# A change to a kernel

A Trainium2 kernel in Tile for eight cores. Each change is traced through the code before it is run; then its result is given, and at the end why.

## The inputs

From the reference program:

~~~python
kernel_name = 'mk_conv_preact_d2_conv_nchw64_d5a6e7'
~~~

The reference program's inputs, by name, type and shape, before any split over the cores:

~~~text
x: bfloat16 [8, 64, 256, 256]
L0_conv_w_LL: bfloat16 [64, 64]
L0_conv_b_LL: bfloat16 [64]
L0_conv_w_LH: bfloat16 [64, 64]
L0_conv_b_LH: bfloat16 [64]
L0_conv_w_HL: bfloat16 [64, 64]
L0_conv_b_HL: bfloat16 [64]
L0_conv_w_HH: bfloat16 [64, 64]
L0_conv_b_HH: bfloat16 [64]
L1_conv_weights1: bfloat16 [64, 64, 32, 32]
L1_conv_weights2: bfloat16 [64, 64, 32, 32]
~~~

## The kernel

This version passes the check below.

~~~python
import math
import ml_dtypes
import numpy as np
from concourse import bass, mybir
from concourse.libnrt import ArmIdentity
from concourse.kernels.custom_comms.operand import get_peer_info
_CORES = ("core_a", "core_b", "hbm")
_RANK_ARM = {a.logical: a for a in (ArmIdentity(k, n=128) for k in range(128))}
BF = mybir.dt.bfloat16
F32 = mybir.dt.float32
ALU = mybir.AluOpType
ACT = mybir.ActivationFunctionType
NB = 8
XR = 6
def input_shard_spec():
    return {
        "x": (None, None, _CORES, None),
        "L1_conv_weights1": (None, None, None, _CORES),
        "L1_conv_weights2": (None, None, None, _CORES),
    }
def _tables():
    n = np.arange(256)
    end = (n == 0) | (n == 255)
    eps_n = np.where(end, 1.0, 2.0)
    low = np.arange(32)
    kk = np.concatenate([low, 224 + low])
    eps_k = np.where((kk == 0) | (kk == 255), 1.0, 2.0)
    cos_l = np.cos(np.pi * n[:, None] * low[None, :] / 255.0)
    cos_k = np.cos(np.pi * n[:, None] * kk[None, :] / 255.0)
    dwf = eps_n[:, None] * cos_l
    dw = np.stack([dwf, dwf[n ^ 1]], 1).reshape(2, 128, 64).transpose(1, 0, 2)
    b01 = np.stack([dwf[0::2].sum(0), dwf[1::2].sum(0)])
    b3 = np.concatenate([-b01.sum(0, keepdims=True), b01]).reshape(3, 8, 4).transpose(0, 2, 1)
    b3 = np.repeat(b3[:, :, :, None], 16, 3).reshape(3, 512).astype(np.float32)
    dh = (eps_n[:, None] * cos_k).reshape(128, 2, 64)
    ck = (cos_k * eps_k[None, :]).T.reshape(2, 2, 16, 128, 2).transpose(1, 0, 2, 4, 3)
    cl = (cos_l * np.where(low == 0, 1.0, 2.0)[None, :]).T
    bf = ml_dtypes.bfloat16
    sgn = np.array([1.0, -1.0])
    mix = np.zeros((2, 64, 2, 2, 2, 64), np.float32)
    bc = np.zeros((4, 2, 3), np.float32)
    for s2 in range(2):
        for a in range(2):
            for eh in range(2):
                for ew in range(2):
                    mix[s2, :, a, eh, ew, :] = 0.25 * sgn[s2 * eh] * sgn[a * ew] * np.eye(64)
                    bc[2 * a + s2, eh, 1 + ew] = 0.5 * sgn[s2 * eh] * sgn[a * ew]
    w1 = np.zeros((128, 774), np.float32)
    w1[:, 0:512] = mix.reshape(128, 512)
    w1[:, 512:640] = np.eye(128)
    w1[:4, 640:646] = bc.reshape(4, 6)
    w2 = np.zeros((128, 640), np.float32)
    w1[:, 646:774] = dw.reshape(128, 128)
    w2[:, 0:128] = dh.reshape(128, 128)
    w2[:64, 128:384] = ck.reshape(64, 256)
    w2[:32, 384:640] = cl
    f = np.zeros((128, 132), np.float32)
    p = np.arange(128)
    f[:, 0:128] = ((p[:, None] % 64) // 2 == (p[None, :] % 64) // 2)
    for q in range(128):
        if q % 32 < 16:
            f[q, 128 + q % 2] = 1.0 / 32.0
            f[q, 130 + q % 2] = 1.0 / (32.0 * 4096.0)
    dc = np.zeros((8, 128, 1), np.float32)
    dc[0, :64, 0] = 510.0 * 510.0
    return w1.astype(bf), w2.astype(bf), f, dc, b3
def kernel(tc, ins, outs):
    nc = tc.nc
    out = outs[0]
    x = ins["x"]
    pid = nc.partition_id()
    t_w1, t_w2, t_f, t_dc, t_b3 = _tables()
    d_w1 = nc.inline_tensor(t_w1, name="tab_w1")
    d_w2 = nc.inline_tensor(t_w2, name="tab_w2")
    d_f = nc.inline_tensor(t_f, name="tab_f")
    d_b3 = nc.inline_tensor(t_b3, name="tab_b3")
    d_dc = nc.inline_tensor(t_dc, name="tab_dc")
    with (
        tc.tile_pool(name="cst", bufs=1) as cst,
        tc.tile_pool(name="wk", bufs=2) as wk,
        tc.tile_pool(name="one", bufs=1) as one,
        tc.tile_pool(name="pb", bufs=2, space=bass.MemoryType.PSUM) as pb,
        tc.tile_pool(name="ps", bufs=2, space=bass.MemoryType.PSUM) as ps,
    ):
        w1t = cst.tile([128, 774], BF, name="w1t")
        w2t = cst.tile([128, 640], BF, name="w2t")
        fc = cst.tile([128, 132], F32, name="fc")
        dcm = cst.tile([128, 1], F32, name="dcm")
        wl1 = cst.tile([128, 64, 128], BF, name="wl1")
        wm = cst.tile([128, 2, 128], F32, name="wm")
        wsum = cst.tile([128, 128], F32, name="wsum")
        bconst = cst.tile([128, 2], F32, name="bconst")
        wn = cst.tile([128, 2, 64], BF, name="wn")
        eps_t = cst.tile([128, 1], F32, name="eps_t")
        b4 = cst.tile([4, 64], BF, name="b4")
        csrc = cst.tile([1, 64], BF, name="csrc")
        cdst = cst.tile([8, NB, 64], BF, name="cdst")
        xb = [cst.tile([128, 16, 256], BF, name=f"xb{i}") for i in range(XR)]
        slots_d = cst.tile([128, 3, 4096], BF, name="slots_d")
        slots_x = [cst.tile([128, 4, 4096], BF, name=f"slots_x{i}") for i in range(2)]
        sg = [cst.tile([128, 2, 128], F32, name=f"sg{i}") for i in range(2)]
        yr = [cst.tile([128, 4, 2, 64], BF, name=f"yr{i}") for i in range(4)]
        b3 = cst.tile([3, 512], F32, name="b3")
        bc3 = cst.tile([3, 128], F32, name="bc3")
        mr3 = [cst.tile([128, 3], F32, name=f"mr3{i}") for i in range(2)]
        gall = [cst.tile([128, 16, 2, 64], BF, name=f"gall{i}") for i in range(3)]
        tz = [cst.tile([128, 64, 2, 2], BF, name=f"tz{i}") for i in range(2)]
        acc = [cst.tile([128, 2, 8], F32, name=f"acc{i}") for i in range(2)]
        mix = w1t[:, 0:512].rearrange("p (a e f) -> p a e f", a=2, e=2)
        idb = w1t[:, 512:640]
        bcf = w1t[0:4, 640:646].rearrange("p (h d) -> p h d", h=2)
        dw = w1t[:, 646:774].rearrange("p (c l) -> p c l", c=2)
        dh = w2t[:, 0:128].rearrange("p (d k) -> p d k", d=2)
        ck = w2t[0:64, 128:384].rearrange("p (d u) -> p d u", d=2)
        cl = w2t[:, 384:640]
        gm = fc[:, 0:128]
        wmode = wl1
        def load_x(b, n=1):
            t = xb[b % XR]
            s = 16 // n
            for j in range(n):
                for d in range(2):
                    nc.sync.dma_start(
                        out=t[64 * d : 64 * d + 64, s * j : s * j + s],
                        in_=x[b].rearrange("c (u d) w -> d c u w", d=2)[d][:, s * j : s * j + s],
                    )
        nc.gpsimd.memset(eps_t[:], 1e-5)
        warm = cst.tile([128, 1], F32, name="warm")
        nc.scalar.activation(out=warm[:], in_=eps_t[:], func=ACT.Sqrt)
        load_x(0, 2)
        for s, nm in enumerate("LL LH HL HH".split()):
            nc.gpsimd.dma_start(out=wn[64 * (s % 2) : 64 * (s % 2) + 64, s // 2], in_=ins["L0_conv_w_" + nm][:, :])
            nc.gpsimd.dma_start(out=b4[s : s + 1, :], in_=ins["L0_conv_b_" + nm][:].rearrange("(p o) -> p o", p=1))
        nc.gpsimd.dma_start(out=dcm[:], in_=d_dc[bass.ds(pid, 1), :, :].rearrange("r p o -> p (r o)"))
        nc.sync.dma_start(out=fc[:], in_=d_f[:, :])
        nc.sync.dma_start(out=w1t[:], in_=d_w1[:, :])
        nc.sync.dma_start(out=b3[:], in_=d_b3[:, :])
        load_x(1, 2)
        nc.sync.dma_start(out=w2t[:], in_=d_w2[:, :])
        def behind(ap):
            nc.sync.keepalive_nop([nc.sync.lower_ap(ap)])
        raw = [xb[XR - 2], xb[XR - 1]]
        prev = w2t[:]
        for o in range(2):
            for h, nm in enumerate(("L1_conv_weights1", "L1_conv_weights2")):
                behind(prev)
                prev = raw[o][64 * h : 64 * h + 64]
                nc.sync.dma_start(out=prev, in_=ins[nm][:, 32 * o : 32 * o + 32].rearrange("i o k l -> i o (k l)"))
        for b in range(2, XR - 2):
            for d in range(2):
                behind(prev)
                prev = xb[b][64 * d : 64 * d + 64]
                nc.sync.dma_start(out=prev, in_=x[b].rearrange("c (u d) w -> d c u w", d=2)[d])
        for i in range(2):
            nc.gpsimd.memset(tz[i][:], 0.0)
            nc.gpsimd.memset(acc[i][:], 0.0)
            nc.gpsimd.memset(mr3[i][:], 0.0)
        nc.gpsimd.memset(csrc[:], 0.0)
        for i in range(3):
            nc.vector.memset(gall[i][:], 0.0)
        recv = [t[:] for t in (slots_d, *slots_x, *sg, *yr, *gall, cdst)]
        with (
            tc.collective(replica_groups=[list(range(8))], shared_outs=recv, sems=10 * NB) as cc,
            tc.manual_schedule(engines={mybir.EngineType.PE, mybir.EngineType.DVE, mybir.EngineType.Activation, mybir.EngineType.Pool, mybir.EngineType.SP}),
        ):
            e1, e2, ey, e3, ec, ls, pd0, pd1, px0, px1 = (cc.sems[i * NB : (i + 1) * NB] for i in range(10))
            flight = []
            def stats_send(st, b, which, sem):
                pst = ps.tile([128, 512], F32, name="sm")
                nc.tensor.matmul(pst[0:2, 0:128], lhsT=st[:], rhs=gm, start=True, stop=True)
                so = wk.tile([2, 128], F32, name=f"so{which}")
                nc.vector.tensor_copy(out=so[:], in_=pst[0:2, 0:128])
                q = 32 * (b % 4)
                dst = sg[which][q : q + 16, b // 4, :]
                n = cc.remote_dma_broadcast_einops(dst, so[:], remote_sem=sem, repeat="R p f -> S (R p) f")
                cc.wait_inc(sem, n, acquire=[dst])
            def stats_recv(b, which):
                q = 32 * (b % 4)
                pst = ps.tile([128, 512], F32, name="sm")
                sel = fc[q : q + 16, 128 + 2 * which : 130 + 2 * which]
                nc.tensor.matmul(pst[:, 0:2], lhsT=sg[which][q : q + 16, b // 4, :], rhs=sel, start=True, stop=True)
                ms = wk.tile([128, 2], F32, name=f"ms{which}")
                nc.vector.tensor_copy(out=ms[:], in_=pst[:, 0:2])
                r = wk.tile([128, 1], F32, name=f"r{which}")
                nc.vector.scalar_tensor_tensor(out=r[:], in0=ms[:, 0:1], scalar=ms[:, 0:1], in1=ms[:, 1:2], op0=ALU.mult, op1=ALU.subtract)
                nc.vector.tensor_scalar(out=r[:], in0=r[:], scalar1=0.0, scalar2=None, op0=ALU.min)
                nc.scalar.activation(out=r[:], in_=r[:], func=ACT.Sqrt, bias=eps_t[:], scale=-1.0)
                nc.vector.reciprocal(out=r[:], in_=r[:])
                return ms, r
            def spectrum(b):
                t = xb[b % XR]
                sp = spec[b] = wk.tile([128, 2, 4, 8, 16], BF, name="spec", bufs=3)
                for uh in range(2):
                    xts = []
                    for wc in range(2):
                        xt = one.tile([128, 8, 128], BF, name="xt", bufs=4)
                        xts.append(xt)
                        pt = pb.tile([128, 8, 128], BF, name="pt")
                        for u in range(8):
                            nc.tensor.transpose(pt[:, u], t[:, 8 * uh + u, 128 * wc : 128 * wc + 128], idb)
                        if (uh, wc) == (0, 1):
                            nc.vector.tensor_copy(out=xt[:], in_=pt[:])
                        else:
                            nc.scalar.copy(out=xt[:], in_=pt[:])
                        yield ((0.55, 0, 0.9, 0, 0.55), (0.55, 1.13, 0, 0, 2.0), (0.55, 0, 0.9, 0, 0.55), (0.55, 0, 0.9, 0, 2.0))[2 * uh + wc]
                    pd_ = ps.tile([128, 512], F32, name="sm")
                    pv = pd_[:].rearrange("p (u f) -> p u f", u=8)
                    for u in range(8):
                        for wc in range(2):
                            nc.tensor.matmul(pv[:, u], lhsT=xts[wc][:, u, :], rhs=dw[:, wc], start=wc == 0, stop=wc == 1)
                    for i in range(2):
                        nc.scalar.copy(
                            out=sp[:, i, :, :, 8 * uh : 8 * uh + 8],
                            in_=pd_[:].rearrange("p (u t s j) -> p t j s u", u=8, t=2, s=8)[:, i])
                    if uh == 0:
                        yield (0.7, 0, 0.7, 0, 0.7)
                done_sp[b] = True
                yield (0.7, 0, 0.7, 0)
            def s1(b):
                t = xb[b % XR]
                st6 = wk.tile([128, 8, 6], F32, name="st6")
                for i in range(8):
                    nc.vector.bn_stats(out=st6[:, i, :], in_=t[:, 2 * i : 2 * i + 2, :].rearrange("p u w -> p (u w)"))
                    yield (0, 0.6, 0, 0) if i < 7 else (0.4, 0.7, 0, 0.1)
                st = wk.tile([128, 2], F32, name="st1")
                nc.vector.bn_aggr(out=st[:], in_=st6[:].rearrange("p a b -> p (a b)"))
                nc.vector.scalar_tensor_tensor(out=st[:, 1:2], in0=st[:, 0:1], scalar=st[:, 0:1], in1=st[:, 1:2], op0=ALU.mult, op1=ALU.add)
                stats_send(st, b, 0, e1[b])
            def prep_weights():
                pst = ps.tile([128, 512], F32, name="sm")
                pw = pst[:, 0:256].rearrange("p (e h o) -> p e h o", e=2, h=2)
                for dy in range(2):
                    for eh in range(2):
                        for a in range(2):
                            nc.tensor.matmul(pw[64 * dy : 64 * dy + 64, :, eh ^ dy, :], lhsT=wn[:, a, :], rhs=mix[:, a, eh, :], start=a == 0, stop=a == 1)
                for h in range(2):
                    nc.tensor.matmul(pst[64 * h : 64 * h + 64, 256:258], lhsT=b4[:], rhs=bcf[:, h, 1:3], start=True, stop=True)
                    nc.tensor.matmul(pst[0:3, 384 + 64 * h : 448 + 64 * h], lhsT=bcf[:, h, :], rhs=b4[:], start=True, stop=True)
                nc.scalar.copy(out=wm[:].rearrange("p a b -> p (a b)"), in_=pst[:, 0:256])
                nc.scalar.copy(out=bconst[:], in_=pst[:, 256:258])
                nc.scalar.copy(out=bc3[:], in_=pst[0:3, 384:512])
                nc.gpsimd.tensor_tensor(out=wsum[:], in0=wm[:, 0], in1=wm[:, 1], op=ALU.add)
            def s2(b):
                t = xb[b % XR]
                ms, r = stats_recv(b, 0)
                a = wk.tile([128, 2, 128], BF, name="a")
                nc.vector.tensor_scalar(out=a[:], in0=wm[:], scalar1=r[:], scalar2=None, op0=ALU.mult)
                mr = mr3[b % 2]
                nc.vector.tensor_tensor(out=mr[:, 0:1], in0=ms[:, 0:1], in1=r[:], op=ALU.mult)
                pst = ps.tile([128, 512], F32, name="sm")
                nc.tensor.matmul(pst[:, 0:1], lhsT=wsum[:], rhs=mr[:, 0:1], start=True, stop=True)
                nc.tensor.matmul(pst[0:3, 128:256], lhsT=mr[:], rhs=wsum[:], start=True, stop=True)
                mwr = wk.tile([128, 1], F32, name="mwr")
                nc.vector.tensor_copy(out=mwr[:], in_=pst[:, 0:1])
                bias = wk.tile([128, 2], F32, name="bias")
                nc.vector.tensor_scalar(out=bias[:], in0=bconst[:], scalar1=mwr[:], scalar2=None, op0=ALU.subtract)
                row = wk.tile([3, 128], F32, name="row")
                nc.vector.tensor_tensor(out=row[:], in0=pst[0:3, 128:256], in1=bc3[:], op=ALU.add)
                ac = acc[b % 2]
                def group(g):
                    xv = t[:, 4 * g : 4 * g + 4, :].rearrange("p u (v d) -> p d u v", d=2)
                    big = pb.tile([128, 2, 512], F32, name="big")
                    for dx in range(2):
                        for k in range(2):
                            nc.tensor.matmul(big[:, dx], lhsT=a[:, dx ^ k, :], rhs=xv[:, k], start=k == 0, stop=(k == 1 and dx == 0))
                        if dx:
                            nc.tensor.matmul(big[:, dx], lhsT=idb, rhs=xv[:, dx], start=False, stop=True)
                    for dx in range(2):
                        src = big[:, dx].rearrange("p (u v) -> p u v", u=4)
                        ao = ac[:, 0, 2 * g + dx : 2 * g + dx + 1]
                        if dx:
                            nc.scalar.activation(out=xv[:, dx], in_=src, func=ACT.Identity, bias=bias[:, dx : dx + 1], scale=1.0, accum_out=ao)
                        else:
                            nc.vector.scalar_tensor_tensor(out=xv[:, dx], in0=src, scalar=bias[:, dx : dx + 1], in1=xv[:, dx], op0=ALU.add, op1=ALU.add, accum_out=ao)
                def square(g):
                    junk = one.tile([128, 1024], BF, name="junk")
                    v = t[:, 4 * g : 4 * g + 4, :].rearrange("p u w -> p (u w)")
                    if b == 0 and g % 2:
                        nc.vector.scalar_tensor_tensor(out=junk[:], in0=v, scalar=1.0, in1=v, op0=ALU.mult, op1=ALU.mult, accum_out=ac[:, 1, g : g + 1])
                    else:
                        nc.scalar.activation(out=junk[:], in_=v, func=ACT.Square, accum_out=ac[:, 1, g : g + 1])
                sq = [(0, 1.1, 0, 0) if b == 0 and g % 2 else (0, 0, 1.05, 0) for g in range(4)]
                yield (1.4, 0.67, 0.67, 0, 1.4)
                group(0)
                yield (1.4, 0.67, 0.67, 0, 1.4)
                group(1)
                yield sq[0] + (0.1,)
                square(0)
                yield (2.0, 0.6, 0, 0.1, 2.0, lambda: done_sp[b])
                sp = spec[b]
                py = ps.tile([128, 512], F32, name="sm")
                for j in range(4):
                    o = py[:, 128 * j : 128 * j + 128]
                    z0, z1 = (sp[:, i, j].rearrange("p s u -> p (s u)") for i in range(2))
                    nc.tensor.matmul(o, lhsT=z0, rhs=a[:, 0, :], start=True, stop=False)
                    nc.tensor.matmul(o, lhsT=z1, rhs=a[:, 1, :], start=False, stop=False)
                    nc.tensor.matmul(o, lhsT=z0, rhs=idb, start=False, stop=False)
                    nc.tensor.matmul(o, lhsT=b3[:, 128 * j : 128 * j + 128], rhs=row[:], start=False, stop=True)
                ys = wk.tile([128, 512], BF, name="ys")
                nc.vector.tensor_copy(out=ys[:], in_=py[:])
                n = cc.remote_dma_broadcast_einops(
                    yr[b % 4][:].rearrange("p j d o -> p (j d o)"), ys[:], remote_sem=ey[b],
                    rearrange="R (S u) f -> S (R u) f", sizes={"S": 8, "u": 16})
                cc.wait_inc(ey[b], n, acquire=[yr[b % 4][:]])
                yield (1.4, 0.67, 0.67, 0, 1.4)
                group(2)
                yield sq[1] + (0.1,)
                square(1)
                yield (1.4, 0.67, 0.67, 0, 1.4)
                group(3)
                conv[b] = True
                yield sq[2]
                square(2)
                yield sq[3]
                square(3)
                yield (0.3, 0.4, 0, 0.1)
                st = wk.tile([128, 2], F32, name="st2")
                nc.vector.tensor_reduce(out=st[:], in_=ac[:], op=ALU.add, axis=mybir.AxisListType.X)
                stats_send(st, b, 1, e2[b])
            def s3(b):
                y = yr[b % 4]
                pst = ps.tile([128, 512], F32, name="sm")
                for l in range(4):
                    for h in range(2):
                        for d in range(2):
                            nc.tensor.matmul(
                                pst[64 * h : 64 * h + 64, 32 * l : 32 * l + 32],
                                lhsT=y[:, l, d, :], rhs=dh[:, d, 32 * h : 32 * h + 32],
                                start=d == 0, stop=d == 1)
                ms, r = stats_recv(b, 1)
                md = wk.tile([128, 1], F32, name="md")
                nc.vector.tensor_tensor(out=md[:], in0=ms[:, 0:1], in1=dcm[:], op=ALU.mult)
                z = tz[b % 2]
                zv = z[:].rearrange("p (k l) m h -> p k l m h", l=4)
                for h in range(2):
                    q = slice(64 * h, 64 * h + 64)
                    src = pst[q, 0:128].rearrange("p (l m k) -> p k l m", l=4, m=2)
                    nc.vector.tensor_scalar(out=zv[q, :, :, :, h], in0=src, scalar1=r[q], scalar2=None, op0=ALU.mult)
                nc.vector.tensor_scalar(out=z[0:64, 0, 0, 0:1], in0=pst[0:64, 0:1], scalar1=md[0:64], scalar2=r[0:64], op0=ALU.subtract, op1=ALU.mult)
                yield (1.9, 0.35, 0, 0, None, lambda: spread[0] == 16)
                pf = ps.tile([128, 512], F32, name="sm")
                for m in range(64):
                    nc.tensor.matmul(pf[:, 4 * m : 4 * m + 4], lhsT=wmode[:, m, :], rhs=z[:, m].rearrange("p m h -> p (m h)"), start=True, stop=True)
                f = wk.tile([128, 4, 4, 16], BF, name="f")
                nc.vector.tensor_copy(out=f[:], in_=pf[:, 0:256].rearrange("p (k l j) -> p l j k", k=16, l=4))
                yield (0.45, 0.35, 0.3, 0)
                ptt = pb.tile([128, 8, 128], BF, name="pt")
                for l in range(4):
                    nc.tensor.transpose(ptt[0:64, l, :], f[:, l].rearrange("p j k -> p (j k)"), idb)
                ft = wk.tile([64, 4, 64], BF, name="ft")
                tv = ptt[:, 0:4, :].rearrange("p l (o m) -> p m l o", m=2)
                nc.vector.tensor_copy(out=ft[0:32], in_=tv[0:32, 0])
                nc.scalar.copy(out=ft[32:64], in_=tv[32:64, 1])
                yield (0.45, 0.35, 0.3, 0.1, None, lambda: b < 2 or done4[b - 2] == 4)
                pg = ps.tile([128, 512], F32, name="sm")
                gs = wk.tile([128, 2, 4, 64], BF, name="gs")
                for d in range(2):
                    nc.tensor.matmul(pg[:, 256 * d : 256 * d + 256], lhsT=ck[:, d, :], rhs=ft[:].rearrange("p l o -> p (l o)"), start=True, stop=True)
                nc.scalar.copy(out=gs[:, 0].rearrange("p l o -> p (l o)"), in_=pg[:, 0:256])
                nc.vector.tensor_copy(out=gs[:, 1].rearrange("p l o -> p (l o)"), in_=pg[:, 256:512])
                ga = gall[b % 3]
                if b:
                    nc.gpsimd.keepalive_nop([nc.gpsimd.lower_ap(gall[(b - 1) % 3][0:32])])
                if b >= 2:
                    nc.gpsimd.clobber_nop([nc.gpsimd.lower_ap(gall[(b + 1) % 3][0:32])])
                n = 0
                for d in range(2):
                    n += cc.remote_dma_broadcast_einops(
                        ga[0:32, :, d, :], gs[:, d], remote_sem=e3[b],
                        rearrange="R (S u) l o -> S (R l) u o", sizes={"S": 8, "u": 16})
                cc.wait_inc(e3[b], n, acquire=[ga[0:32]])
            def s4(b):
                t = xb[b % XR]
                ga = gall[b % 3]
                for g in range(4):
                    big = pb.tile([128, 4, 256], F32, name="big")
                    for u in range(4):
                        if u >= 2:
                            nc.tensor.matmul(big[:, u, :], lhsT=idb, rhs=t[:, 4 * g + u, :], start=True, stop=False)
                        nc.tensor.matmul(big[:, u, :], lhsT=ga[:, 4 * g + u].rearrange("p d o -> p (d o)"), rhs=cl, start=u < 2, stop=True)
                    dst = t[:, 4 * g : 4 * g + 4, :]
                    nc.vector.tensor_tensor(out=dst[:, 0:2], in0=big[:, 0:2], in1=dst[:, 0:2], op=ALU.add)
                    nc.scalar.copy(out=dst[:, 2:4], in_=big[:, 2:4])
                    done4[b] += 1
                    if g < 3:
                        yield (0.9, 0.6, 0.5, 0, 0.9)
            def credit(b):
                nc.gpsimd.clobber_nop([nc.gpsimd.lower_ap(slots_d[:]), nc.gpsimd.lower_ap(slots_x[b % 2][:])])
                n = cc.remote_dma_broadcast_einops(cdst[:, b, :], csrc[:], remote_sem=ec[b], repeat="R p f -> S (R p) f")
                cc.wait_inc(ec[b], n, acquire=[cdst[:, b, :]])
                nc.gpsimd.clobber_nop([nc.gpsimd.lower_ap(cdst[:, b, :])])
            def write(b, src, r, u0, u1):
                us = 0.091 * (u1 - u0)
                for d in range(2):
                    ahead, k = 0.0, len(flight)
                    while k and ahead < 3.0:
                        k -= 1
                        ahead += flight[k][1]
                    if ahead >= 3.0 and k:
                        nc.sync.clobber_nop([nc.sync.lower_ap(flight[k - 1][0])])
                    dst = out[b].rearrange("o (r u d) w -> r d o u w", r=8, d=2)[r, d][:, u0:u1]
                    part = src[64 * d : 64 * d + 64]
                    flight.append((part, us))
                    nc.sync.dma_start(out=dst, in_=part, cond=pid == 0)
            def peer(base, r):
                return get_peer_info(_RANK_ARM[base + r].pa, _RANK_ARM[base].pa)
            def sent(b, r, base):
                cc.wait_inc(ls[b], 2 * peer(base, r).peer_dma_mask.bit_count(), acquire_for_writing=[xb[b % XR][:]], block_collective=True)
            def send(b, h):
                t = xb[b % XR]
                flat = t[:].rearrange("p u w -> p (u w)")
                sx = slots_x[b % 2]
                w = slice(2048 * h, 2048 * h + 2048)
                sd, px = (pd0, pd1)[h][b], (px0, px1)[h][b]
                for arm in tc.SwitchCoreId([mybir.EngineType.Pool], n=128):
                    r = arm.logical % 8
                    base = arm.logical - r
                    if r:
                        if h == 0 and b >= 2:
                            sent(b - 2, r, base)
                        p = peer(base, r)
                        dst, sem = (slots_d[:, r - 1, w], sd) if r < 4 else (sx[:, r - 4, w], px)
                        cc.remote_dma(dst, flat[:, w], remote_sem=sem, local_sem=ls[b], pid=p.peer_pid, routing_id=p.peer_routing_id, dma_engine_mask=p.peer_dma_mask)
                    else:
                        got = [sum(peer(base, q).peer_dma_mask.bit_count() for q in qs) for qs in (range(1, 4), range(4, 8))]
                        cc.wait_inc(sd, got[0], acquire=[slots_d[:, :, w]])
                        cc.wait_inc(px, got[1], acquire=[sx[:, :, w]])
            def writes(b):
                t = xb[b % XR]
                sx = slots_x[b % 2]
                def part(tile, i, h):
                    return tile[:, i, 2048 * h : 2048 * h + 2048].rearrange("p (u w) -> p u w", u=8)
                for h in range(2):
                    write(b, t[:, 8 * h : 8 * h + 8], 0, 8 * h, 8 * h + 8)
                for h in range(2):
                    for r in range(1, 4):
                        write(b, part(slots_d, r - 1, h), r, 8 * h, 8 * h + 8)
                    if b == 0:
                        for r in range(4, 8):
                            write(b, part(sx, r - 4, h), r, 8 * h, 8 * h + 8)
                if b:
                    for h in range(2):
                        for r in range(4, 8):
                            write(b, part(sx, r - 4, h), r, 8 * h, 8 * h + 8)
            done4 = [0] * NB
            done_sp = [False] * NB
            conv = [False] * NB
            spec = [None] * NB
            ended = [[False] * NB for _ in range(4)]
            loaded = [9.0, 12.0, 25.0, 29.0] + [None] * (NB - 4)
            out_at = [None] * NB
            clock = [0.0]
            def image(b):
                stages = (s1, s2, s3, s4)
                first = ((0, 0.6, 0, 0), (0.3, 1.0, 0.2, 0), (1.2, 1.8, 0.2, 0), (0.9, 0.6, 0.5, 0, 0.9))
                ready = (
                    lambda: loaded[b] is not None and (b == 0 or ended[0][b - 1]),
                    lambda: b == 0 or conv[b - 1],
                    lambda: b == 0 or ended[2][b - 1],
                    lambda: b == 0 or ended[3][b - 1],
                )
                for i in range(4):
                    c = first[i] + (None,) * (5 - len(first[i])) + (ready[i],)
                    yield c, (2.5 if i else 0.0), ((lambda: loaded[b]) if i == 0 else None)
                    for c in stages[i](b):
                        yield c, 0.15, None
                    ended[i][b] = True
            def prelude(b):
                yield (0.55, 0, 0.9, 0, 0.55, lambda: loaded[b] is not None and (b < 2 or conv[b - 2]) and (b == 0 or done_sp[b - 1])), 0.0, lambda: loaded[b]
                for c in spectrum(b):
                    yield c, 0.0, None
            def sender(b):
                for h in range(2):
                    def ok(h=h):
                        return done4[b] >= 2 * h + 2 and (b == 0 or out_at[b - 1] is not None)
                    yield (0, 0, 0, 0.1, None, ok), 0.5, (lambda: 0.0 if b == 0 else out_at[b - 1] + 12.0)
                    if h == 0 and b:
                        credit(b)
                    send(b, h)
                if 2 <= b and b - 2 + XR < NB:
                    load_x(b - 2 + XR)
                    loaded[b - 2 + XR] = clock[0] + 8.0
                writes(b)
                out_at[b] = max(clock[0] + 3.0, 0.0 if b == 0 else out_at[b - 1] + 23.3)
            spread = [0]
            def spreader():
                for o in range(2):
                    v = raw[o][:].rearrange("p u w -> p (u w)").rearrange("p (c q) -> p q c", q=64)
                    for i in range(8):
                        dst, src = wl1[:, 8 * i : 8 * i + 8, 64 * o : 64 * o + 64], v[:, 8 * i : 8 * i + 8]
                        on_act = i % 3 == 2
                        yield ((0, 0, 0.55, 0) if on_act else (0, 0, 0, 0.9)), 0.0, (19.0 if o == 0 and i == 0 else None)
                        if on_act:
                            nc.scalar.copy(out=dst, in_=src)
                        else:
                            nc.gpsimd.tensor_copy(out=dst, in_=src)
                        spread[0] += 1
                for b in range(XR - 2, XR):
                    load_x(b)
                    loaded[b] = clock[0] + 4.0 + 4.0 * (b - XR + 2)
            def drive(gens):
                free = [0.0] * 4
                live = []
                def step(entry, at):
                    try:
                        c, pre, floor = next(entry["g"])
                    except StopIteration:
                        live.remove(entry)
                        return
                    entry.update(c=tuple(c) + (None,) * (6 - len(c)), at=at + pre, floor=floor)
                for rank, g in gens:
                    e = {"g": g, "rank": rank}
                    live.append(e)
                    step(e, 0.0)
                while live:
                    best = None
                    for e in live:
                        c = e["c"]
                        if c[5] is not None and not c[5]():
                            continue
                        at = e["at"]
                        fl = e["floor"]
                        if fl is not None:
                            fl = fl() if callable(fl) else fl
                            at = max(at, fl)
                        lead = next((i for i in range(4) if c[i] > 0), 3)
                        at = max(at, free[lead])
                        if any(
                            o["rank"] < e["rank"] and o["floor"] is None and at < o["at"] and (o["c"][5] is None or o["c"][5]())
                            and any(c[i] > 0 and o["c"][i] > 0 and at + c[i] > o["at"] + 0.3 for i in range(4))
                            for o in live
                        ):
                            at += 0.8
                        key = (at, e["rank"])
                        if best is None or key < best[0]:
                            best = (key, e)
                    assert best is not None, "no step can run"
                    (at, _), e = best
                    c = e["c"]
                    end = at
                    for i in range(4):
                        if c[i] > 0:
                            free[i] = max(free[i], at + (0.3 if end > at else 0.0)) + c[i]
                            end = max(end, free[i])
                    clock[0] = at
                    step(e, at + c[4] if c[4] is not None else end)
            prep_weights()
            drive([(b, image(b)) for b in range(NB)] + [(b + 0.3, prelude(b)) for b in range(NB)] + [(b - 0.5, sender(b)) for b in range(NB)] + [(NB, spreader())])
            for arm in tc.SwitchCoreId([mybir.EngineType.Pool], n=128):
                r = arm.logical % 8
                if r:
                    for b in range(NB - 2, NB):
                        sent(b, r, arm.logical - r)
~~~

## The check

Each version is built for the chip and then run in the instruction-level simulator with its race detector on. The run must end, and the outputs must be finite and agree with the reference within bounds. A version can fail by a data race, a semaphore race, a deadlock, NaN or inf, wrong values, a read of memory that it has not written, or a refusal by the build. The simulator fills memory that was never written with NaN and refuses most reads of bytes that still belong to an earlier tile. Tile gives a tile its slot at its first write; tiles of one tag take their slots in the order in which the code first writes them, while other ready work may be reordered; a deadlock over slots is found when the kernel is built.

## Change 1, to the kernel above

~~~diff
--- before.py
+++ after.py
@@ -198,11 +198,11 @@
                         pt = pb.tile([128, 8, 128], BF, name="pt")
                         for u in range(8):
                             nc.tensor.transpose(pt[:, u], t[:, 8 * uh + u, 128 * wc : 128 * wc + 128], idb)
-                        if (uh, wc) == (0, 1):
+                        if wc and b:
                             nc.vector.tensor_copy(out=xt[:], in_=pt[:])
                         else:
                             nc.scalar.copy(out=xt[:], in_=pt[:])
-                        yield ((0.55, 0, 0.9, 0, 0.55), (0.55, 1.13, 0, 0, 2.0), (0.55, 0, 0.9, 0, 0.55), (0.55, 0, 0.9, 0, 2.0))[2 * uh + wc]
+                        yield
                     pd_ = ps.tile([128, 512], F32, name="sm")
                     pv = pd_[:].rearrange("p (u f) -> p u f", u=8)
                     for u in range(8):
@@ -212,20 +212,18 @@
                         nc.scalar.copy(
                             out=sp[:, i, :, :, 8 * uh : 8 * uh + 8],
                             in_=pd_[:].rearrange("p (u t s j) -> p t j s u", u=8, t=2, s=8)[:, i])
-                    if uh == 0:
-                        yield (0.7, 0, 0.7, 0, 0.7)
-                done_sp[b] = True
-                yield (0.7, 0, 0.7, 0)
+                    yield
             def s1(b):
                 t = xb[b % XR]
                 st6 = wk.tile([128, 8, 6], F32, name="st6")
                 for i in range(8):
                     nc.vector.bn_stats(out=st6[:, i, :], in_=t[:, 2 * i : 2 * i + 2, :].rearrange("p u w -> p (u w)"))
-                    yield (0, 0.6, 0, 0) if i < 7 else (0.4, 0.7, 0, 0.1)
+                    yield
                 st = wk.tile([128, 2], F32, name="st1")
                 nc.vector.bn_aggr(out=st[:], in_=st6[:].rearrange("p a b -> p (a b)"))
                 nc.vector.scalar_tensor_tensor(out=st[:, 1:2], in0=st[:, 0:1], scalar=st[:, 0:1], in1=st[:, 1:2], op0=ALU.mult, op1=ALU.add)
                 stats_send(st, b, 0, e1[b])
+                yield
             def prep_weights():
                 pst = ps.tile([128, 512], F32, name="sm")
                 pw = pst[:, 0:256].rearrange("p (e h o) -> p e h o", e=2, h=2)
@@ -243,6 +241,7 @@
             def s2(b):
                 t = xb[b % XR]
                 ms, r = stats_recv(b, 0)
+                yield
                 a = wk.tile([128, 2, 128], BF, name="a")
                 nc.vector.tensor_scalar(out=a[:], in0=wm[:], scalar1=r[:], scalar2=None, op0=ALU.mult)
                 mr = mr3[b % 2]
@@ -259,14 +258,14 @@
                 ac = acc[b % 2]
                 def group(g):
                     xv = t[:, 4 * g : 4 * g + 4, :].rearrange("p u (v d) -> p d u v", d=2)
-                    big = pb.tile([128, 2, 512], F32, name="big")
+                    bigs = [pb.tile([128, 512], F32, name="big", bufs=4) for _ in range(2)]
                     for dx in range(2):
                         for k in range(2):
-                            nc.tensor.matmul(big[:, dx], lhsT=a[:, dx ^ k, :], rhs=xv[:, k], start=k == 0, stop=(k == 1 and dx == 0))
+                            nc.tensor.matmul(bigs[dx][:], lhsT=a[:, dx ^ k, :], rhs=xv[:, k], start=k == 0, stop=(k == 1 and dx == 0))
                         if dx:
-                            nc.tensor.matmul(big[:, dx], lhsT=idb, rhs=xv[:, dx], start=False, stop=True)
+                            nc.tensor.matmul(bigs[dx][:], lhsT=idb, rhs=xv[:, dx], start=False, stop=True)
                     for dx in range(2):
-                        src = big[:, dx].rearrange("p (u v) -> p u v", u=4)
+                        src = bigs[dx][:].rearrange("p (u v) -> p u v", u=4)
                         ao = ac[:, 0, 2 * g + dx : 2 * g + dx + 1]
                         if dx:
                             nc.scalar.activation(out=xv[:, dx], in_=src, func=ACT.Identity, bias=bias[:, dx : dx + 1], scale=1.0, accum_out=ao)
@@ -279,14 +278,12 @@
                         nc.vector.scalar_tensor_tensor(out=junk[:], in0=v, scalar=1.0, in1=v, op0=ALU.mult, op1=ALU.mult, accum_out=ac[:, 1, g : g + 1])
                     else:
                         nc.scalar.activation(out=junk[:], in_=v, func=ACT.Square, accum_out=ac[:, 1, g : g + 1])
-                sq = [(0, 1.1, 0, 0) if b == 0 and g % 2 else (0, 0, 1.05, 0) for g in range(4)]
-                yield (1.4, 0.67, 0.67, 0, 1.4)
+                yield
                 group(0)
-                yield (1.4, 0.67, 0.67, 0, 1.4)
+                yield
                 group(1)
-                yield sq[0] + (0.1,)
                 square(0)
-                yield (2.0, 0.6, 0, 0.1, 2.0, lambda: done_sp[b])
+                yield
                 sp = spec[b]
                 py = ps.tile([128, 512], F32, name="sm")
                 for j in range(4):
@@ -302,23 +299,22 @@
                     yr[b % 4][:].rearrange("p j d o -> p (j d o)"), ys[:], remote_sem=ey[b],
                     rearrange="R (S u) f -> S (R u) f", sizes={"S": 8, "u": 16})
                 cc.wait_inc(ey[b], n, acquire=[yr[b % 4][:]])
-                yield (1.4, 0.67, 0.67, 0, 1.4)
+                square(1)
+                yield
                 group(2)
-                yield sq[1] + (0.1,)
-                square(1)
-                yield (1.4, 0.67, 0.67, 0, 1.4)
+                yield
                 group(3)
-                conv[b] = True
-                yield sq[2]
                 square(2)
-                yield sq[3]
+                yield
                 square(3)
-                yield (0.3, 0.4, 0, 0.1)
                 st = wk.tile([128, 2], F32, name="st2")
                 nc.vector.tensor_reduce(out=st[:], in_=ac[:], op=ALU.add, axis=mybir.AxisListType.X)
                 stats_send(st, b, 1, e2[b])
+                yield
             def s3(b):
                 y = yr[b % 4]
+                ms, r = stats_recv(b, 1)
+                yield
                 pst = ps.tile([128, 512], F32, name="sm")
                 for l in range(4):
                     for h in range(2):
@@ -327,7 +323,6 @@
                                 pst[64 * h : 64 * h + 64, 32 * l : 32 * l + 32],
                                 lhsT=y[:, l, d, :], rhs=dh[:, d, 32 * h : 32 * h + 32],
                                 start=d == 0, stop=d == 1)
-                ms, r = stats_recv(b, 1)
                 md = wk.tile([128, 1], F32, name="md")
                 nc.vector.tensor_tensor(out=md[:], in0=ms[:, 0:1], in1=dcm[:], op=ALU.mult)
                 z = tz[b % 2]
@@ -337,13 +332,13 @@
                     src = pst[q, 0:128].rearrange("p (l m k) -> p k l m", l=4, m=2)
                     nc.vector.tensor_scalar(out=zv[q, :, :, :, h], in0=src, scalar1=r[q], scalar2=None, op0=ALU.mult)
                 nc.vector.tensor_scalar(out=z[0:64, 0, 0, 0:1], in0=pst[0:64, 0:1], scalar1=md[0:64], scalar2=r[0:64], op0=ALU.subtract, op1=ALU.mult)
-                yield (1.9, 0.35, 0, 0, None, lambda: spread[0] == 16)
+                yield
                 pf = ps.tile([128, 512], F32, name="sm")
                 for m in range(64):
                     nc.tensor.matmul(pf[:, 4 * m : 4 * m + 4], lhsT=wmode[:, m, :], rhs=z[:, m].rearrange("p m h -> p (m h)"), start=True, stop=True)
                 f = wk.tile([128, 4, 4, 16], BF, name="f")
                 nc.vector.tensor_copy(out=f[:], in_=pf[:, 0:256].rearrange("p (k l j) -> p l j k", k=16, l=4))
-                yield (0.45, 0.35, 0.3, 0)
+                yield
                 ptt = pb.tile([128, 8, 128], BF, name="pt")
                 for l in range(4):
                     nc.tensor.transpose(ptt[0:64, l, :], f[:, l].rearrange("p j k -> p (j k)"), idb)
@@ -351,7 +346,7 @@
                 tv = ptt[:, 0:4, :].rearrange("p l (o m) -> p m l o", m=2)
                 nc.vector.tensor_copy(out=ft[0:32], in_=tv[0:32, 0])
                 nc.scalar.copy(out=ft[32:64], in_=tv[32:64, 1])
-                yield (0.45, 0.35, 0.3, 0.1, None, lambda: b < 2 or done4[b - 2] == 4)
+                yield
                 pg = ps.tile([128, 512], F32, name="sm")
                 gs = wk.tile([128, 2, 4, 64], BF, name="gs")
                 for d in range(2):
@@ -369,21 +364,24 @@
                         ga[0:32, :, d, :], gs[:, d], remote_sem=e3[b],
                         rearrange="R (S u) l o -> S (R l) u o", sizes={"S": 8, "u": 16})
                 cc.wait_inc(e3[b], n, acquire=[ga[0:32]])
+                yield
             def s4(b):
                 t = xb[b % XR]
                 ga = gall[b % 3]
                 for g in range(4):
-                    big = pb.tile([128, 4, 256], F32, name="big")
-                    for u in range(4):
-                        if u >= 2:
-                            nc.tensor.matmul(big[:, u, :], lhsT=idb, rhs=t[:, 4 * g + u, :], start=True, stop=False)
-                        nc.tensor.matmul(big[:, u, :], lhsT=ga[:, 4 * g + u].rearrange("p d o -> p (d o)"), rhs=cl, start=u < 2, stop=True)
-                    dst = t[:, 4 * g : 4 * g + 4, :]
-                    nc.vector.tensor_tensor(out=dst[:, 0:2], in0=big[:, 0:2], in1=dst[:, 0:2], op=ALU.add)
-                    nc.scalar.copy(out=dst[:, 2:4], in_=big[:, 2:4])
-                    done4[b] += 1
-                    if g < 3:
-                        yield (0.9, 0.6, 0.5, 0, 0.9)
+                    for h in range(2):
+                        big = pb.tile([128, 2, 256], F32, name="big", bufs=4)
+                        for i in range(2):
+                            u = 4 * g + 2 * h + i
+                            if h:
+                                nc.tensor.matmul(big[:, i, :], lhsT=idb, rhs=t[:, u, :], start=True, stop=False)
+                            nc.tensor.matmul(big[:, i, :], lhsT=ga[:, u].rearrange("p d o -> p (d o)"), rhs=cl, start=h == 0, stop=True)
+                        dst = t[:, 4 * g + 2 * h : 4 * g + 2 * h + 2, :]
+                        if h:
+                            nc.scalar.copy(out=dst, in_=big[:])
+                        else:
+                            nc.vector.tensor_tensor(out=dst, in0=big[:], in1=dst, op=ALU.add)
+                    yield
             def credit(b):
                 nc.gpsimd.clobber_nop([nc.gpsimd.lower_ap(slots_d[:]), nc.gpsimd.lower_ap(slots_x[b % 2][:])])
                 n = cc.remote_dma_broadcast_einops(cdst[:, b, :], csrc[:], remote_sem=ec[b], repeat="R p f -> S (R p) f")
@@ -442,110 +440,72 @@
                     for h in range(2):
                         for r in range(4, 8):
                             write(b, part(sx, r - 4, h), r, 8 * h, 8 * h + 8)
-            done4 = [0] * NB
-            done_sp = [False] * NB
-            conv = [False] * NB
             spec = [None] * NB
-            ended = [[False] * NB for _ in range(4)]
-            loaded = [9.0, 12.0, 25.0, 29.0] + [None] * (NB - 4)
-            out_at = [None] * NB
-            clock = [0.0]
-            def image(b):
-                stages = (s1, s2, s3, s4)
-                first = ((0, 0.6, 0, 0), (0.3, 1.0, 0.2, 0), (1.2, 1.8, 0.2, 0), (0.9, 0.6, 0.5, 0, 0.9))
-                ready = (
-                    lambda: loaded[b] is not None and (b == 0 or ended[0][b - 1]),
-                    lambda: b == 0 or conv[b - 1],
-                    lambda: b == 0 or ended[2][b - 1],
-                    lambda: b == 0 or ended[3][b - 1],
-                )
-                for i in range(4):
-                    c = first[i] + (None,) * (5 - len(first[i])) + (ready[i],)
-                    yield c, (2.5 if i else 0.0), ((lambda: loaded[b]) if i == 0 else None)
-                    for c in stages[i](b):
-                        yield c, 0.15, None
-                    ended[i][b] = True
-            def prelude(b):
-                yield (0.55, 0, 0.9, 0, 0.55, lambda: loaded[b] is not None and (b < 2 or conv[b - 2]) and (b == 0 or done_sp[b - 1])), 0.0, lambda: loaded[b]
-                for c in spectrum(b):
-                    yield c, 0.0, None
-            def sender(b):
-                for h in range(2):
-                    def ok(h=h):
-                        return done4[b] >= 2 * h + 2 and (b == 0 or out_at[b - 1] is not None)
-                    yield (0, 0, 0, 0.1, None, ok), 0.5, (lambda: 0.0 if b == 0 else out_at[b - 1] + 12.0)
-                    if h == 0 and b:
-                        credit(b)
-                    send(b, h)
-                if 2 <= b and b - 2 + XR < NB:
-                    load_x(b - 2 + XR)
-                    loaded[b - 2 + XR] = clock[0] + 8.0
-                writes(b)
-                out_at[b] = max(clock[0] + 3.0, 0.0 if b == 0 else out_at[b - 1] + 23.3)
-            spread = [0]
-            def spreader():
+            def spread():
                 for o in range(2):
                     v = raw[o][:].rearrange("p u w -> p (u w)").rearrange("p (c q) -> p q c", q=64)
                     for i in range(8):
                         dst, src = wl1[:, 8 * i : 8 * i + 8, 64 * o : 64 * o + 64], v[:, 8 * i : 8 * i + 8]
-                        on_act = i % 3 == 2
-                        yield ((0, 0, 0.55, 0) if on_act else (0, 0, 0, 0.9)), 0.0, (19.0 if o == 0 and i == 0 else None)
-                        if on_act:
+                        if i % 2:
                             nc.scalar.copy(out=dst, in_=src)
                         else:
                             nc.gpsimd.tensor_copy(out=dst, in_=src)
-                        spread[0] += 1
-                for b in range(XR - 2, XR):
-                    load_x(b)
-                    loaded[b] = clock[0] + 4.0 + 4.0 * (b - XR + 2)
-            def drive(gens):
-                free = [0.0] * 4
-                live = []
-                def step(entry, at):
-                    try:
-                        c, pre, floor = next(entry["g"])
-                    except StopIteration:
-                        live.remove(entry)
-                        return
-                    entry.update(c=tuple(c) + (None,) * (6 - len(c)), at=at + pre, floor=floor)
-                for rank, g in gens:
-                    e = {"g": g, "rank": rank}
-                    live.append(e)
-                    step(e, 0.0)
-                while live:
-                    best = None
-                    for e in live:
-                        c = e["c"]
-                        if c[5] is not None and not c[5]():
-                            continue
-                        at = e["at"]
-                        fl = e["floor"]
-                        if fl is not None:
-                            fl = fl() if callable(fl) else fl
-                            at = max(at, fl)
-                        lead = next((i for i in range(4) if c[i] > 0), 3)
-                        at = max(at, free[lead])
-                        if any(
-                            o["rank"] < e["rank"] and o["floor"] is None and at < o["at"] and (o["c"][5] is None or o["c"][5]())
-                            and any(c[i] > 0 and o["c"][i] > 0 and at + c[i] > o["at"] + 0.3 for i in range(4))
-                            for o in live
-                        ):
-                            at += 0.8
-                        key = (at, e["rank"])
-                        if best is None or key < best[0]:
-                            best = (key, e)
-                    assert best is not None, "no step can run"
-                    (at, _), e = best
-                    c = e["c"]
-                    end = at
-                    for i in range(4):
-                        if c[i] > 0:
-                            free[i] = max(free[i], at + (0.3 if end > at else 0.0)) + c[i]
-                            end = max(end, free[i])
-                    clock[0] = at
-                    step(e, at + c[4] if c[4] is not None else end)
+                            yield
+            def tail(b):
+                if 2 <= b and b - 2 + XR < NB:
+                    load_x(b - 2 + XR)
+                writes(b)
+            gens = {k: [f(b) for b in range(NB)] for k, f in (("bn", s1), ("sp", spectrum), ("s2", s2), ("s3", s3), ("s4", s4))}
+            gens["sw"] = [spread()]
+            def go(k, b, n=1):
+                if b < len(gens[k]):
+                    for _ in range(n):
+                        next(gens[k][b], None)
+            def slots(*rows):
+                for row in rows:
+                    for item in row:
+                        if callable(item):
+                            item()
+                        else:
+                            go(*item)
+            go("bn", 0, 4)
+            go("sp", 0, 2)
+            go("bn", 0, 4)
+            go("sp", 0, 3)
+            go("bn", 0)
             prep_weights()
-            drive([(b, image(b)) for b in range(NB)] + [(b + 0.3, prelude(b)) for b in range(NB)] + [(b - 0.5, sender(b)) for b in range(NB)] + [(NB, spreader())])
+            go("sp", 0)
+            slots(
+                [("bn", 1), ("sp", 1)],
+                [("bn", 1), ("sp", 1), ("sw", 0)],
+                [("s2", 0), ("sw", 0)],
+                [("s2", 0), ("sp", 1), ("sw", 0)],
+                [("s2", 0), ("sw", 0)],
+                [("s2", 0), ("bn", 1), ("sw", 0)],
+                [("s2", 0), ("sp", 1)],
+                [("s2", 0), ("bn", 1), ("sp", 1)],
+                [("s2", 0), ("bn", 1), ("sw", 0)],
+                [("s2", 0), ("bn", 1), ("sp", 1), ("sw", 0)],
+                [("bn", 1, 3), ("sw", 0)],
+            )
+            for b in range(XR - 2, XR):
+                load_x(b)
+            for b in range(NB):
+                n = b + 1
+                m = b + 2
+                slots(
+                    [("s2", n), ("sp", m), ("s3", b), ("bn", m)],
+                    [("s3", b), ("s2", n), ("sp", m), ("bn", m)],
+                    [("s3", b), ("s2", n), ("bn", m)],
+                    [("s3", b), ("s2", n), ("sp", m), ("bn", m)],
+                    [("s3", b), ("s2", n), ("bn", m)],
+                    [("s2", n), ("sp", m), ("bn", m)],
+                    [("s2", n), ("sp", m), ("bn", m)],
+                    [("s4", b), ("bn", m, 2)],
+                    [("s2", n), ("s4", b), (lambda: b and credit(b)), (lambda: send(b, 0)), ("sp", m)],
+                    [("s4", b)],
+                    [("s4", b), (lambda: send(b, 1)), (lambda: tail(b))],
+                )
             for arm in tc.SwitchCoreId([mybir.EngineType.Pool], n=128):
                 r = arm.logical % 8
                 if r:
~~~

### Trace

1. Hunks in order.
 - spectrum: the `xt` copy moves to VectorE when `wc and b`; yields become plain; `done_sp` goes.
 - s1: plain yields, plus one after `stats_send`.
 - s2: a yield after `stats_recv`; `group` takes two one-bank `big` tiles, `bufs=4`; `square(1)` moves ahead of `group(2)`.
 - s3: `stats_recv(b, 1)` moves ahead of the `pst` matmuls; the guards on `spread` and `done4` go.
 - s4: each `g` uses two `[128, 2, 256]` tiles of tag `big`.
 - Driver: `image`, `prelude`, `sender`, `spreader` and `drive` are replaced by fixed `slots` rows; `spread()` fills `wl1`, and `load_x(4)`, `load_x(5)` follow the prefix.

2. PSUM space. `big` was 4 KiB times 2, or 4 banks; it is now 2 KiB times 4, still 4 banks. `pt` is 8*128*2 = 2 KiB, 2 banks. `sm` takes 2 banks. The total is 8, which fits.

3. Does splitting `big` break accumulation? In `group`, dx=0 has k=0 with `start=True` and k=1 without; dx=1 adds the `idb` matmul. Each group now owns a bank. In s4 with h=1, i=0 runs start then accumulate, and only then does i=1 start in the same bank. The Trainium skill's PSUM page says such a start clears bits and not data, and i=0 is finished by then. With h=0 each output has a single matmul with start. The sums hold.

4. New operands. VectorE `tensor_tensor` in s4 has one PSUM input (`big`) and one SBUF input, within the one-PSUM-input rule. The `xt` copy from PSUM bf16 to SBUF is a legal VectorE read. Both shapes in s4 are `[128, 2, 256]`.

5. Do the s1 and spectrum counts reach the ends of their generators? s1 has 8 yields in the loop and one after the send: 9 nexts. Image 0: 4+4+1 = 9. Image 1: six single calls and `("bn", 1, 3)` = 9. In the loop, m gets seven singles and a 2 = 9. Spectrum has 3 yields per uh, so 6. Image 0: 2+3+1 = 6. Image 1: prefix rows 1, 2, 4, 7, 8, 10 = 6. In the loop: rows 1, 2, 4, 6, 7, 9 = 6. All complete.

6. s2 steps: recv; scales; group 0; group 1 and square 0; spectrum product and square 1; group 2; group 3 and square 2; square 3 and send. That is 8. Image 0: prefix rows 3 to 10 = 8. In the loop: rows 1 to 7 and 9 = 8. The product step for image 0 is in row 7, after spectrum 0; for n it comes in row 5 of iteration b = n-1, with spectrum n completed an iteration earlier. `square(1)` follows `group(1)`, which wrote its rows.

7. s3 has 5 nexts, rows 1 to 5; s4 has 4, rows 8 to 11. `send(b, 0)` follows g=1, which covers rows 0 to 7 of `t`, matching half 0; `send(b, 1)` follows g=3. `sent(b - 2)` runs in `send(b, 0)`, before `tail(b)` loads image b+4 into that slot: b=2 loads image 6 into xb[0]. s1 for image 6 starts at b=4, after that load. The order holds.

8. Semaphores. Each `e1`, `e2`, `ey`, `e3`, `ec` entry is still indexed by b. `credit(b)` still precedes `send(b, 0)` for b of 1 and above. The final `sent` covers b = 6 and 7. The increments and waits match the old ones.

9. Does `spread()` run to its end? The new `yield` has the indentation of `nc.gpsimd.tensor_copy(out=dst, in_=src)`, so it lies inside the `else`, and only even i yields. Over o=0 and o=1 the yields come after i = 0, 2, 4, 6 each: 8 yields. The first next copies (o=0, i=0). The second copies i=1 and i=2. The fourth ends at i=6. The fifth copies (0,7) and (1,0). The eighth copies (1,5) and (1,6) and stops there. The copy (1,7) needs a ninth next.

10. Count of `("sw", 0)`: prefix rows 2, 3, 4, 5, 6, 9, 10, 11. That is 8. `go` performs `next` once for each, since no third element is given. The loop over b contains no "sw" item and no line after it advances `gens["sw"]`. So the scalar copy for o=1, i=7 is never issued. Its destination is `wl1[:, 56:64, 64:128]`.

11. Is that region written elsewhere? `wl1` comes from `cst.tile([128, 64, 128], BF, name="wl1")`; `spread` is its only writer, and no memset touches it. It is one tile in a bufs=1 pool, so no older tile supplies bytes.

12. Who reads it? In s3, `lhsT=wmode[:, m, :]` for m in 0..63, with `wmode = wl1`. For m = 56 to 63, columns 64 to 127 are unwritten on every core. The first trip is image 0, loop row 3. Before the change, `spread[0] == 16` held that step back; the guard is gone. The unwritten bytes are NaN in the simulator and would enter `pf`, `f`, and through s4 the output. The missing bytes themselves are the fault; NaN is its consequence.

13. `load_x(4)` and `load_x(5)` overwrite `raw` after the copies that were issued; the access tracking orders those. That adds no earlier fault.

14. Weighing: PSUM space, accumulation, step counts and semaphores close. The unwritten eighth of the second half of `wl1` is read on every schedule at the first s3. The forecast is a read of memory never written, with a report as NaN the nearest alternative.

Verdict before the run: it reads memory that it has not written, or goes out of bounds (chance of passing: 4 in 100).

### Result

The version read memory that it had not written, or went out of bounds.

~~~text
concourse.bass_interp.WorkerFailure: Worker process crashed during simulation: 1 (exit code 1), 2 (exit code 1), 3 (exit code 1), 4 (exit code 1), 6 (exit code 1), 7 (exit code 1), 8 (exit code 1)
Worker 1 raised RuntimeError: Attempt to read data for sbuf tensor wl1_120 (id: 10) accessed memory that's partially uninitialized
(The other workers' errors are in this exception's `raised`, and on stderr.)
~~~

## Trying a fix

Steps 9 to 12 already found this fault. The message's `wl1_120` is the tile `wl1`; "partially uninitialized" fits `wl1[:, 56:64, 64:128]`, left unwritten because the eighth and last `("sw", 0)` stops `spread()` before the ScalarE copy of o=1, i=7. A repair must issue all 16 copies in eight calls, so the `yield` belongs after each odd `i`.

~~~diff
--- before.py
+++ after.py
@@ -449,7 +449,7 @@
                         if i % 2:
                             nc.scalar.copy(out=dst, in_=src)
+                            yield
                         else:
                             nc.gpsimd.tensor_copy(out=dst, in_=src)
-                            yield
             def tail(b):
                 if 2 <= b and b - 2 + XR < NB:
~~~

Each call now issues one even copy on Pool and the next odd one on ScalarE, so eight calls issue 16 copies and fill `wl1` before `load_x(4)` and `load_x(5)` reuse `raw`. No tile, semaphore or space total changes. The other generators' counts come out complete. The remaining risk is a race in the new fixed order, which the early stop may have hidden; recounting the ring reuse finds none. Chance of passing: 85 in 100.

The patched version passed the check.

The run confirms that the patch cures the fault: all 16 copies are issued, and no hidden race appeared in this check; the patched version was not run on a chip. It gives up no part of the change. "A repair must issue all 16 copies in eight calls" is too strong: by the code, a ninth `next` in the prefix would also issue the last copy.

## Why change 1 failed

The check decides the case: a plain matmul's read of `lhsT` bytes that the version has not written fails, and `s3(0)` reads all of `wmode` in its third step. Before the change, `drive` ran the spreader to its end, and the guard `spread[0] == 16` held that step back until every copy had been issued.

A chip would be harmed too, by the code: half of the weight columns of eight modes would be whatever SBUF held, giving wrong outputs (not run).

The trace in hindsight. Steps 9 to 12 decided it: the count of yields against the count of calls, and the unguarded read in s3. The patched version passes with the new driver otherwise as it was, which settles the doubts on PSUM space, accumulation, step counts and semaphores for this check. Recounted: PSUM 4 + 2 + 2 = 8 banks; s1 9, spectrum 6, s2 8, s3 5, s4 4 nexts; all agree with the rows.

Step 12 is right that never-written bytes are NaN in the simulator, as the check says, but false in that they "would enter `pf`": the simulator refused the read of `wl1`, so nothing from them entered `pf`. Step 13's "the access tracking orders those" stands: Tile tracks the reads and writes of each tile, and the patched version keeps those loads with the race detector on. No second fault appeared.

To carry over. When a self-exhausting driver is replaced by a fixed count of `next` calls, count the yields actually reached, by indentation and branch, and check that the work after the last one is issued before its buffer is read.
